# A change to a kernel

A Trainium2 kernel in raw Bass. Each change is traced through the code before it is run; then its result is given, and at the end why.

## The inputs

From the reference program:

~~~python
kernel_name = 'mk_recurrent_d1_jaxref_r4_f56dfe'
_drawn_inputs = setup_inputs
def setup_inputs(seed: int=0):
    np.random.seed(seed)
    _w = jnp.asarray
    def _L0_attn_setup():
        import jax, jax.numpy as jnp
        import numpy as np
        HEADS = 16
        key = jax.random.key(seed)
        ks = jax.random.split(key, 5)
        B, T, D = (2, 512, 512)
        s = 0.02
        return {'x': jax.random.normal(ks[0], (B, T, D), dtype=jnp.float32), 'Wq': jax.random.normal(ks[1], (D, D), dtype=jnp.float32) * s, 'Wk': jax.random.normal(ks[2], (D, D), dtype=jnp.float32) * s, 'Wv': jax.random.normal(ks[3], (D, D), dtype=jnp.float32) * s, 'Wo': jax.random.normal(ks[4], (D, D), dtype=jnp.float32) * s}
    _L0_attn_in = _L0_attn_setup()
    def _L0_ffn_setup():
        import jax, jax.numpy as jnp
        import numpy as np
        LN_EPS = 1e-05
        Q_EPS = 1e-05
        def ternary_quantize(w):
            scale = jnp.mean(jnp.abs(w))
            return jnp.clip(jnp.round(w / (scale + Q_EPS)), -1.0, 1.0)
        def layernorm(x, gamma, beta):
            mu = jnp.mean(x, axis=-1, keepdims=True)
            var = jnp.mean(jnp.square(x - mu), axis=-1, keepdims=True)
            return (x - mu) * jax.lax.rsqrt(var + LN_EPS) * gamma + beta
        key = jax.random.key(seed)
        k_x, k_w = jax.random.split(key)
        B, S, D_IN, D_OUT = (4, 512, 512, 512)
        x = jax.random.normal(k_x, (B, S, D_IN), dtype=jnp.float32)
        std = np.sqrt(2.0 / D_OUT).astype(np.float32)
        weight = jax.random.normal(k_w, (D_OUT, D_IN), dtype=jnp.float32) * std
        bias = jnp.zeros((D_OUT,), dtype=jnp.float32)
        ln_gamma = jnp.ones((D_IN,), dtype=jnp.float32)
        ln_beta = jnp.zeros((D_IN,), dtype=jnp.float32)
        return {'x': x, 'weight': weight, 'bias': bias, 'ln_gamma': ln_gamma, 'ln_beta': ln_beta}
    _L0_ffn_in = _L0_ffn_setup()
    _d = {'L0_attn_x': _L0_attn_in['x'], 'L0_attn_Wq': _L0_attn_in['Wq'], 'L0_attn_Wk': _L0_attn_in['Wk'], 'L0_attn_Wv': _L0_attn_in['Wv'], 'L0_attn_Wo': _L0_attn_in['Wo'], 'L0_ffn_weight': _L0_ffn_in['weight'], 'L0_ffn_bias': _L0_ffn_in['bias'], 'L0_ffn_ln_gamma': _L0_ffn_in['ln_gamma'], 'L0_ffn_ln_beta': _L0_ffn_in['ln_beta']}
    _x0 = _d['L0_attn_x']
    _d['L0_attn_x'] = jax.random.normal(jax.random.fold_in(jax.random.key(seed), 1), (2, 2048, 512), dtype=_x0.dtype)
    del _x0
    return _d
def setup_inputs(seed=0):
    import zlib
    import numpy as np
    out = dict(_drawn_inputs(seed))
    spreads = {'L0_ffn_bias': (0.0, 0.8), 'L0_ffn_ln_gamma': (1.0, 0.6), 'L0_ffn_ln_beta': (0.0, 0.8)}
    factors = {'L0_attn_Wq': 8.0, 'L0_attn_Wk': 8.0}
    for name, (base, spread) in spreads.items():
        noise = np.random.default_rng([zlib.crc32(name.encode()), seed]).standard_normal(out[name].shape)
        drawn = base * np.exp(spread * noise) if base else spread * noise
        out[name] = jnp.asarray(drawn.astype(out[name].dtype))
    for name, factor in factors.items():
        out[name] = (out[name] * factor).astype(out[name].dtype)
    return out
~~~

## The kernel

This version passes the check below. Parts that the changes do not touch are left out, as marked.

~~~python
from contextlib import ExitStack
import concourse.bass as bass
from concourse import mybir
F32 = mybir.dt.float32
F32R = mybir.dt.float32r
BF16 = mybir.dt.bfloat16
F16 = mybir.dt.float16
ACT = mybir.ActivationFunctionType
ALU = mybir.AluOpType
AX = mybir.AxisListType
P = 128
B, T, D, H = 2, 2048, 512, 16
DH = D // H
KT = D // P
HQ = P // DH
NQ = H // HQ
NQUAD = B * NQ
CW = 512
NCH = T // CW
CT = CW // P
NT = T // P
SCALE = float(T) ** -0.5
EPS = 1e-5
BIG = 1e30
STACK = 3 * DH
MROW = STACK
NSTEP = sum(CT * c + CT for c in range(NCH))
STEPS = [(c, j) for c in range(NCH) for j in range(CT * c + CT)]
NPAIR = HQ // 2
START = 8
# ... lines 31 to 96 left out
    parts = [(s, h, step_time(s)) for s in range(NSTEP) for h in range(HQ)]
# ... lines 98 to 126 left out
def build(nc, x, Wq, Wk, Wv, Wo, Wf, bias, gamma, beta, out):
    top = ExitStack()
    with top:
        def sem(name):
            return top.enter_context(nc.semaphore(name))
        def sbuf(stack, name, shape, dt):
            return stack.enter_context(nc.sbuf_tensor(name, shape, dt))
        def psum(stack, name, shape):
            return stack.enter_context(nc.psum_tensor(name, shape, F32))
        q_hi = nc.dram_tensor("q_hi", [B * D, T], F32).ap()
        q_lo = nc.dram_tensor("q_lo", [B * D, T], F32).ap()
        k_hi = nc.dram_tensor("k_hi", [B * D, T], F32).ap()
        k_lo = nc.dram_tensor("k_lo", [B * D, T], F32).ap()
        v_quad = nc.dram_tensor("v_quad", [NQUAD * P, NT * P], F32).ap()
        v_cum = nc.dram_tensor("v_cum", [B * D, T], F32).ap()
        m_rows = nc.dram_tensor("m_rows", [NQUAD * 2 * HQ, T // 2], F32).ap()
        gate = nc.dram_tensor("gate", [B * T, D], F32).ap()
        num_t = nc.dram_tensor("num_t", [B * D, T], F32).ap()
        l_rows = nc.dram_tensor("l_rows", [B * H, T], F32).ap()
        r_rows = nc.dram_tensor("r_rows", [B * H, T], F32).ap()
        ident = sbuf(top, "ident", [P, P], F32)
        ones = sbuf(top, "ones", [P, P], F32)
        pa = ExitStack()
# ... lines 150 to 165 stand in the diff
        cs = [sbuf(pa, f"cs{i}", [P, CW], F32) for i in range(NQ)]
        carry = sbuf(pa, "carry", [P, NQ], F32)
        zb = [sbuf(pa, f"zb{i}", [P, D], F32) for i in range(2)]
        gs = [sbuf(pa, f"gs{i}", [P, D], F32) for i in range(2)]
        bias_b = sbuf(pa, "bias_b", [P, D], F32)
        zeros = sbuf(pa, "zeros", [P, CW], F32)
# ... lines 172 to 183 stand in the diff
        pa.close()
        pc = ExitStack()
        Qs, Ks, Vs = [], [], []
        for i in range(2):
            Qs.append(sbuf(pc, f"Qs{i}", [P, HQ, T], F32R))
# ... lines 189 to 218 left out
        xr = [sbuf(pd, f"xr{i}", [P, CT, D], F32) for i in range(2)]
        gr = [sbuf(pd, f"gr{i}", [P, CT, D], F32) for i in range(2)]
        oo = [sbuf(pd, f"oo{i}", [P, CT, D], F32) for i in range(2)]
        sg = [sbuf(pd, f"sg{i}", [P, D], F32) for i in range(2)]
        psD = [psum(pd, f"psD{i}", [P, D]) for i in range(8)]
# ... lines 224 to 230 stand in the diff
        wlo_done = sem("wlo_done")
        wabs_done = sem("wabs_done")
        wtot_done = sem("wtot_done")
        wprep = sem("wprep")
        tern_done = sem("tern_done")
        wf_done = sem("wf_done")
        T_full = sem("T_full")
        V_full = sem("V_full")
        P_full = sem("P_full")
        ln_own = sem("ln_own")
# ... lines 241 to 250 stand in the diff
        lo_done = sem("lo_done")
        st_out = [sem(f"st_out{i}") for i in range(4)]
        vs_done = sem("vs_done")
        vs_out = sem("vs_out")
        cs_done = sem("cs_done")
        carry_done = sem("carry_done")
        cs_out = [sem(f"cs_out{i}") for i in range(NQ)]
        zb_done = sem("zb_done")
        gs_done = sem("gs_done")
        gs_out = [sem(f"gs_out{i}") for i in range(2)]
# ... lines 261 to 268 left out
        mx_done = sem("mx_done")
        mtop_done = sem("mtop_done")
        mrow_done = sem("mrow_done")
        mrow_in = sem("mrow_in")
        m0_out = sem("m0_out")
        e_in = [sem(f"e_in{i}") for i in range(2)]
        S_full = sem("S_full")
        exp_done = sem("exp_done")
# ... lines 277 to 279 left out
        pv_done = sem("pv_done")
        sel_done = sem("sel_done")
        later_done = sem("later_done")
        sum_done = sem("sum_done")
        L_full = sem("L_full")
        E_done = sem("E_done")
        sub_done = sem("sub_done")
        SE_done = sem("SE_done")
        NE_done = sem("NE_done")
        ost_done = sem("ost_done")
        lst_done = sem("lst_done")
# ... lines 291 to 304 left out
        sg_done = sem("sg_done")
        oo_done = sem("oo_done")
        oo_out = [sem(f"oo_out{i}") for i in range(2)]
        x_v = x.rearrange("b (c j p) d -> (b c) p j d", p=P, j=CT)
        out_v = out.rearrange("b (c j p) d -> (b c) p j d", p=P, j=CT)
# ... lines 310 to 320 stand in the diff
            for s in range(4):
                eng.wait_ge(st_out[s], START + NCHUNK * 2 * 32)
            eng.wait_ge(vs_out, START + NCHUNK * NQ * 16)
            for m in range(NQ):
                eng.wait_ge(cs_out[m], START + NCHUNK * 16)
# ... lines 326 to 332 stand in the diff
            for s in range(2):
                eng.wait_ge(ost_out[s], START + NQUAD * NCH // 2 * 16)
                eng.wait_ge(lst_out[s], START + NQUAD * NCH // 2 * 16)
            eng.wait_ge(L_full, START + NQUAD * NCH)
            eng.wait_ge(NE_done, START + NQUAD * NCH)
            eng.wait_ge(ost_done, START + NQUAD * NCH)
        def quads(body):
            for qn in range(NQUAD):
                body(qn, qn % 2, qn < NQUAD - 1, qn > 0)
        def numerators(b, c):
            return num_t[bass.ds(b * D, D), c * CW:(c + 1) * CW].rearrange("(k p) w -> p k w", p=P)
        all_banks = [bank[:] for bank in psM] + [bank[:] for bank in psS]
# ... lines 345 to 347 left out
        def weights(s, h):
            c, j = STEPS[s]
            return Pb[s % RING][:, h, :] if j else acc[c % 2][h // 2][:, h % 2, :]
        def batches(eng, body):
# ... lines 352 to 362 stand in the diff
                sp.dma_start(gam[:, k:k + 1], gamma.rearrange("(k p u) -> k p u", p=P, u=1)[k]).then_inc(bias_in, 16)
                sp.dma_start(bet[:, k:k + 1], beta.rearrange("(k p u) -> k p u", p=P, u=1)[k]).then_inc(bias_in, 16)
# ... lines 365 to 396 stand in the diff
                def heads(a):
                    return a[bass.ds(qn * P, P), cols].rearrange("(h d) t -> d h t", d=DH)
                into = (kq_low, kq_high)[half][par]
                for g, (qa, ka) in enumerate(((q_hi, k_hi), (q_lo, k_hi), (q_hi, k_lo))):
                    rows = slice(g * DH, (g + 1) * DH)
                    sp.dma_start(Qs[par][rows, :, cols].bitcast(F32), heads(qa)).then_inc(into, 16)
                    sp.dma_start(Ks[par][rows, :, cols].bitcast(F32), heads(ka)).then_inc(into, 16)
            def load_values(qn, par):
                sp.dma_start(Vs[par][:], v_quad[bass.ds(qn * P, P), :].rearrange("p (j n) -> p j n", n=P)).then_inc(v_in[par], 16)
            def store_maxima(m, half):
                e, cols = 2 * m + half, slice(half * T // 2, (half + 1) * T // 2)
# ... lines 408 to 413 left out
            def load_chunk(m, c):
                i, cols = c % 2, slice(c * CW, (c + 1) * CW)
# ... lines 416 to 495 left out
            def batch(b, more):
                if more:
                    denominators(b + 1)
                for c in range(NCH):
                    n = b * NCH + c
                    if c == 0:
                        sp.wait_ge(mul_done, START + n * KT)
                        spread(b, NCH - 1)
                        if more:
                            reciprocals(b + 1)
                    if more and c < NCH - 1:
                        sp.wait_ge(mul_done, START + (n + 1) * KT)
                        spread(b + 1, c)
                    sp.wait_ge(oo_done, START + (n + 1) * CT)
                    sp.dma_start(out_v[n], oo[c % 2][:]).then_inc(oo_out[c % 2], 16)
            batches(sp, batch)
            for s in range(2):
                sp.wait_ge(oo_out[s], START + NCHUNK // 2 * 16)
        @block.gpsimd
        def _(pool):
            g = nc.gpsimd
            g.memset(ones[:], 1.0).then_inc(const_a, 1)
            g.memset(zeros[:], 0.0).then_inc(const_a, 1)
            g.memset(mhalf[:], -0.5).then_inc(const_a, 1)
            pool.wait_ge(const_a, 3)
# ... lines 521 to 532 stand in the diff
            g.memset(negm[:], 0.0).then_inc(const_c, 1)
            pool.wait_ge(const_c, 2)
            g.affine_select(out=negm[:], in_=negm[:], compare_op=ALU.is_ge, fill=-BIG, base=CW - P,
                            pattern=[[-1, CW]], channel_multiplier=1).then_inc(const_c, 1)
# ... lines 537 to 545 left out
            def quad(qn, par, more, follows):
# ... lines 547 to 570 left out
                for gr, (c, j) in enumerate(GROUPS):
# ... lines 572 to 580 left out
                    if gr == FIRST[c] + (c > 0):
# ... lines 582 to 590 left out
                        g.tensor_tensor(E[i][:], later[:], E[i][:], ALU.mult).then_inc(NE_done, 1)
            quads(quad)
            with pool.Fori(0, B) as b:
                for c in range(NCH):
                    pool.wait_ge(ac_in[c], (b + 1) * 16)
                    pool.wait_ge(r_in[c], (b + 1) * H * 16)
                    for k in range(KT):
                        g.tensor_tensor(ac[c][:, k, :], ac[c][:, k, :], rb[c][:, k, :], ALU.mult).then_inc(mul_done, 1)
        @block.scalar
        def _(act):
            a = nc.scalar
# ... lines 602 to 649 stand in the diff
                    kind, m, *rest = ENTRIES[n]
                    if kind == "turn":
                        half, i = rest
                        act.wait_ge(M_full, n + 1)
                        if m > 0:
                            act.wait_ge((mrow_in, m0_out)[i], START + (2 * m + half - 1) * (HQ * 16, 16)[i])
                        a.mul(mrow[half][i][:], all_banks[max_bank(n)][0:HQ * HALF, 0:P], -1.0).then_inc(mrow_done, 1)
# ... lines 657 to 688 left out
            def high(n, c):
                act.wait_ge(D_full, START + (n - 1) * CT)
                for k in range(KT):
                    act.wait_ge(mul_done, START + n * KT + k + 1)
                    a.copy(ah[c % 2][:, k, :], ac[c][:, k, :]).then_inc(ah_done, 1)
# ... lines 694 to 699 left out
            def batch(b, more):
                for c in range(NCH):
                    n = b * NCH + c
                    follows = more or c < NCH - 1
                    if follows:
                        high(n + 1, (c + 1) % NCH)
                    if c == 0:
                        act.wait_ge(al_done, START + n * KT)
                        act.dma_start(ac[NCH - 1][:], numerators(b, NCH - 1)).then_inc(ac_in[NCH - 1], 16)
                    if more and c < NCH - 1:
                        act.wait_ge(al_done, START + (n + 1) * KT)
                        act.dma_start(ac[c][:], numerators(b + 1, c)).then_inc(ac_in[c], 16)
                    if follows:
                        act.wait_ge(oo_done, START + n * CT)
                        load_xg(n + 1, (c + 1) % NCH)
            batches(act, batch)
# ... lines 716 to 721 stand in the diff
            v.tensor_scalar(wsc[:, 0:1], psW[:, 0:1], 1.0 / (D * D), EPS, ALU.mult, ALU.add).then_inc(wprep, 1)
            dve.wait_ge(wprep, 1)
# ... lines 724 to 816 stand in the diff
                flat = mx[:].rearrange("p (h t) c -> p h (t c)", h=HQ)
                for n in entries:
                    kind, m, *rest = ENTRIES[n]
                    if kind == "bank":
# ... lines 821 to 823 left out
                        bank = all_banks[max_bank(n)]
                        if diagonal(segs[0]):
                            for z, (h, tile, k0, _) in enumerate(segs):
                                part = bank[:, z * w:(z + 1) * w]
                                slot = tile * MXC + k0 // CW
                                ins = v.tensor_tensor_reduce(out=part, in0=part, in1=negm[:, CW - w:], scale=1.0, scalar=-3e38,
                                                             op0=ALU.add, op1=ALU.max, accum_out=flat[:, h, slot:slot + 1])
                        else:
                            ins = v.tensor_reduce(flat[:, heads, slots], bank[:, 0:ns * w].rearrange("p (a b c) -> p a b c", a=nh, c=w),
# ... lines 833 to 877 left out
            def low(n, c):
                for k in range(KT):
                    dve.wait_ge(ah_done, n * KT + k + 1)
                    v.tensor_tensor(al[c % 2][:, k, :], ac[c][:, k, :], ah[c % 2][:, k, :].bitcast(F32), ALU.subtract).then_inc(al_done, 1)
            low(0, 0)
            def batch(b, more):
                for c in range(NCH):
                    n = b * NCH + c
                    if more or c < NCH - 1:
                        low(n + 1, (c + 1) % NCH)
                    if more and c == 0:
                        reciprocals(b + 1)
                    dve.wait_ge(xg_in[c % 2], (b * 2 + c // 2 + 1) * 32)
                    dve.wait_ge(oo_out[c % 2], START + (b * 2 + c // 2) * 16)
                    for j in range(CT):
                        dve.wait_ge(D_full, START + n * CT + j + 1)
                        v.tensor_tensor(sg[j % 2][:], psD[4 * (c % 2) + j][:], gr[c % 2][:, j, :], ALU.mult).then_inc(sg_done, 1)
                        dve.wait_ge(sg_done, START + n * CT + j + 1)
                        v.tensor_tensor(oo[c % 2][:, j, :], sg[j % 2][:], xr[c % 2][:, j, :], ALU.add).then_inc(oo_done, 1)
            batches(dve, batch)
        @block.tensor
# ... lines 899 to 985 stand in the diff
                for n in entries:
                    kind, m, *rest = ENTRIES[n]
                    bank, before = all_banks[max_bank(n)], used_before(n)
                    if before is not None and ENTRIES[before][0] == "bank":
                        pe.wait_ge(mx_done, START + banks_upto(before))
                    elif before is not None:
                        pe.wait_ge(mrow_done, START + turns_upto(before))
# ... lines 993 to 1003 left out
                    for z, (h, tile, k0, w) in enumerate(segs):
                        ins = t.matmul(bank[:, z * w:(z + 1) * w], Q[0:STACK, h, tile * P:(tile + 1) * P],
# ... lines 1006 to 1030 left out
            def quad(qn, par, more, follows):
                V = Vs[par]
# ... lines 1033 to 1119 left out
~~~

## The check

Each version is built for the chip and then run in the instruction-level simulator with its race detector on. The run must end, and the outputs must be finite and agree with the reference within bounds. A version can fail by a data race, a semaphore race, a deadlock, NaN or inf, wrong values, a read of memory that it has not written, or a refusal by the build. The simulator fills memory that was never written with NaN and refuses most reads of bytes that still belong to an earlier tile.

## Change 1, to the kernel above

~~~diff
--- before.py
+++ after.py
@@ -150,16 +150,12 @@
         w_hi = [sbuf(pa, f"w_hi{i}", [P, KT, D], F32R) for i in range(3)]
         w_lo = [sbuf(pa, f"w_lo{i}", [P, KT, D], F32R) for i in range(3)]
         wf_t = sbuf(pa, "wf_t", [P, KT, D], F32R)
-        xt = [sbuf(pa, f"xt{i}", [P, CT, D], F32) for i in range(2)]
+        xt = sbuf(pa, "xt", [P, CT, D], F32)
         xn = sbuf(pa, "xn", [P, CT, D], F32)
-        zn = sbuf(pa, "zn", [P, CT, D], F32)
-        staging = ExitStack()
-        w_stage = [sbuf(staging, f"w_stage{i}", [P, KT, D], F32) for i in range(4)]
-        staging.close()
-        odd = [sbuf(pa, f"{name}1", [P, KT, CW], F32R) for name in ("xh", "xl", "yh", "yl")]
-        even = [sbuf(pa, f"{name}0", [P, KT, CW], F32R) for name in ("xh", "xl", "yh", "yl")]
-        xh, xl, yh, yl = ([even[i], odd[i]] for i in range(4))
-        yf = [sbuf(pa, f"yf{i}", [P, CW], F32) for i in range(2)]
+        xh = [sbuf(pa, f"xh{i}", [P, KT, CW], F32R) for i in range(2)]
+        xl = [sbuf(pa, f"xl{i}", [P, KT, CW], F32R) for i in range(2)]
+        yh = sbuf(pa, "yh", [P, KT, CW], F32R)
+        yl = sbuf(pa, "yl", [P, KT, CW], F32R)
         st_hi = [sbuf(pa, f"st_hi{i}", [P, CW], F32R) for i in range(4)]
         st_lo = [sbuf(pa, f"st_lo{i}", [P, CW], F32R) for i in range(4)]
         vs = sbuf(pa, "vs", [P, CT, D], F32)
@@ -172,12 +168,15 @@
         gam = sbuf(pa, "gam", [P, KT], F32)
         bet = sbuf(pa, "bet", [P, KT], F32)
         stats = sbuf(pa, "stats", [P, CT, 6], F32)
-        mv = [sbuf(pa, f"mv{i}", [P, CT, 2], F32) for i in range(2)]
+        mv = sbuf(pa, "mv", [P, CT, 2], F32)
         ve = [sbuf(pa, f"ve{i}", [P, CT], F32) for i in range(2)]
-        rstd = [sbuf(pa, f"rstd{i}", [P, CT], F32) for i in range(2)]
+        rstd = sbuf(pa, "rstd", [P, CT], F32)
+        vr = sbuf(pa, "vr", [P, CT], F32)
+        r2 = [sbuf(pa, f"r2{i}", [P, CT], F32) for i in range(2)]
         mhalf = sbuf(pa, "mhalf", [P, CT], F32)
         wabs = sbuf(pa, "wabs", [P, 1], F32)
         wsc = sbuf(pa, "wsc", [P, 4], F32)
+        w_stage = [sbuf(pa, f"w_stage{i}", [P, KT, D], F32) for i in range(4)]
         psT = [psum(pa, f"psT{i}", [P, CW]) for i in range(4)]
         psP = [psum(pa, f"psP{i}", [P, CW]) for i in range(4)]
         psW = psT[3]
@@ -224,7 +223,7 @@
         pd.close()
         const_a = sem("const_a")
         bias_in = sem("bias_in")
-        xt_in = [sem(f"xt_in{i}") for i in range(2)]
+        xt_in = sem("xt_in")
         xt_used = sem("xt_used")
         w_in = [sem(f"w_in{i}") for i in range(4)]
         whi_done = sem("whi_done")
@@ -241,10 +240,12 @@
         dve_waited = sem("dve_waited")
         ve_done = sem("ve_done")
         rstd_done = sem("rstd_done")
-        zn_done = sem("zn_done")
+        vr_done = sem("vr_done")
         xh_done = sem("xh_done")
         xl_done = sem("xl_done")
-        yf_done = sem("yf_done")
+        bet_done = sem("bet_done")
+        B_full = sem("B_full")
+        bias_done = sem("bias_done")
         yh_done = sem("yh_done")
         yl_done = sem("yl_done")
         hi_done = sem("hi_done")
@@ -310,11 +311,10 @@
         gate_t = gate.rearrange("(n p) d -> n p d", p=P)
         gate_v = gate.rearrange("(n j p) d -> n p j d", p=P, j=CT)
         w_q, w_k, w_v, w_o, w_f = (w.rearrange("(k p) n -> p k n", p=P) for w in (Wq, Wk, Wv, Wo, Wf))
-        NTU = 2 * KT
-        NPU = 3 * KT + CT
+        AT_GATE, AT_KEYS, AT_VALUES, NPU = NQ, NQ + CT, 2 * NQ + CT, 2 * NQ + 2 * CT
         NCHUNK = B * NCH
         last_step = [STEPS.index((c, CT * c + CT - 1)) for c in range(NCH)]
-        credited = [mrow_done, m0_out, P_full, yl_done, yf_done, V_full, vs_out, gs_done, cs_done, zb_done, carry_done, ost_done, lst_done, L_full, mrow_in, pv_done, sum_done, sel_done, later_done, SE_done, NE_done, exp_done, mx_done, sub_done, oo_done, sg_done, E_done,
+        credited = [mrow_done, m0_out, P_full, yl_done, V_full, vs_out, gs_done, cs_done, zb_done, carry_done, ost_done, lst_done, L_full, mrow_in, pv_done, sum_done, sel_done, later_done, SE_done, NE_done, exp_done, mx_done, sub_done, oo_done, sg_done, E_done,
                     *st_out, *gs_out, *cs_out, *ost_out, *lst_out, *oo_out, mul_done, al_done, D_full]
         block = top.enter_context(nc.Block())
         def phase_a_over(eng):
@@ -326,7 +326,7 @@
             for s in range(2):
                 eng.wait_ge(gs_out[s], START + NCHUNK * (CT // 2) * 16)
             eng.wait_ge(carry_done, START + NCHUNK * NQ)
-            eng.wait_ge(T_full, KT + NCHUNK * NTU)
+            eng.wait_ge(T_full, KT + NCHUNK * KT)
             eng.wait_ge(V_full, START + NCHUNK * NQ)
             eng.wait_ge(P_full, START + NCHUNK * NPU)
         def attention_over(eng):
@@ -352,11 +352,16 @@
             with eng.Fori(0, B - 1) as b:
                 body(b, True)
             body(B - 1, False)
+        def turned(m, k):
+            return (KT if m else 0) + m * KT + k + 1
+        def chunks(body):
+            for n in range(NCHUNK):
+                body(n, n % NCH, n + 1 < NCHUNK)
         @block.sync
         def _(sp):
+            sp.dma_start(xt[:], x_v[0]).then_inc(xt_in, 16)
+            sp.dma_start(w_stage[1][:], w_q).then_inc(w_in[1], 16)
             sp.dma_start(w_stage[0][:], w_f).then_inc(w_in[0], 16)
-            sp.dma_start(xt[0][:], x_v[0]).then_inc(xt_in[0], 16)
-            sp.dma_start(w_stage[1][:], w_q).then_inc(w_in[1], 16)
             for s in credited:
                 sp.sem_inc(s, START)
             for k in range(KT):
@@ -365,32 +370,36 @@
             sp.dma_start(bias_b[:], bias.rearrange("(u n) -> u n", u=1).broadcast_to([P, D])).then_inc(bias_in, 16)
             sp.dma_start(w_stage[2][:], w_k).then_inc(w_in[2], 16)
             sp.dma_start(w_stage[3][:], w_v).then_inc(w_in[3], 16)
-            sp.dma_start(xt[1][:], x_v[1]).then_inc(xt_in[1], 16)
-            def batch(b, more):
-                for c in range(NCH):
-                    n = b * NCH + c
-                    if more or c < NCH - 2:
-                        sp.wait_ge(xt_used, n + 1)
-                        sp.dma_start(xt[c % 2][:], x_v[n + 2]).then_inc(xt_in[c % 2], 16)
-                    cols = slice(c * CW, (c + 1) * CW)
-                    for k in range(2 * NQ):
-                        hi, lo = (q_hi, q_lo) if k < NQ else (k_hi, k_lo)
-                        rows = bass.ds(b * D + (k % NQ) * P, P)
-                        sp.wait_ge(hi_done, n * 2 * NQ + k + 1)
-                        sp.dma_start(hi[rows, cols], st_hi[k % 4][:].bitcast(F32)).then_inc(st_out[k % 4], 16)
-                        sp.wait_ge(lo_done, n * 2 * NQ + k + 1)
-                        sp.dma_start(lo[rows, cols], st_lo[k % 4][:].bitcast(F32)).then_inc(st_out[k % 4], 16)
-                    sp.wait_ge(vs_done, (n + 1) * CT)
-                    for m in range(NQ):
-                        sp.dma_start(v_quad[bass.ds(b * D + m * P, P), cols].rearrange("p (j n) -> p j n", n=P),
-                                     vs[:, :, m * P:(m + 1) * P]).then_inc(vs_out, 16)
-                    for j in range(CT):
-                        sp.wait_ge(gs_done, START + n * CT + j + 1)
-                        sp.dma_start(gate_t[n * CT + j], gs[j % 2][:]).then_inc(gs_out[j % 2], 16)
-                    for m in range(NQ):
-                        sp.wait_ge(cs_done, START + n * NQ + m + 1)
-                        sp.dma_start(v_cum[bass.ds(b * D + m * P, P), cols], cs[m][:]).then_inc(cs_out[m], 16)
-            batches(sp, batch)
+            def load_x(n):
+                sp.wait_ge(xt_used, n)
+                sp.dma_start(xt[:], x_v[n]).then_inc(xt_in, 16)
+            load_x(1)
+            def chunk(n, c, ahead):
+                b, cols = n // NCH, slice(c * CW, (c + 1) * CW)
+                def store_parts(k):
+                    hi, lo = (q_hi, q_lo) if k < NQ else (k_hi, k_lo)
+                    rows = bass.ds(b * D + (k % NQ) * P, P)
+                    sp.wait_ge(hi_done, n * 2 * NQ + k + 1)
+                    sp.dma_start(hi[rows, cols], st_hi[k % 4][:].bitcast(F32)).then_inc(st_out[k % 4], 16)
+                    sp.wait_ge(lo_done, n * 2 * NQ + k + 1)
+                    sp.dma_start(lo[rows, cols], st_lo[k % 4][:].bitcast(F32)).then_inc(st_out[k % 4], 16)
+                for k in range(NQ):
+                    store_parts(k)
+                if n + 2 < NCHUNK:
+                    load_x(n + 2)
+                for j in range(CT):
+                    sp.wait_ge(gs_done, START + n * CT + j + 1)
+                    sp.dma_start(gate_t[n * CT + j], gs[j % 2][:]).then_inc(gs_out[j % 2], 16)
+                for k in range(NQ, 2 * NQ):
+                    store_parts(k)
+                sp.wait_ge(vs_done, (n + 1) * CT)
+                for m in range(NQ):
+                    sp.dma_start(v_quad[bass.ds(b * D + m * P, P), cols].rearrange("p (j n) -> p j n", n=P),
+                                 vs[:, :, m * P:(m + 1) * P]).then_inc(vs_out, 16)
+                for m in range(NQ):
+                    sp.wait_ge(cs_done, START + n * NQ + m + 1)
+                    sp.dma_start(v_cum[bass.ds(b * D + m * P, P), cols], cs[m][:]).then_inc(cs_out[m], 16)
+            chunks(chunk)
             phase_a_over(sp)
             def load_half(qn, par, half):
                 cols = slice(half * T // 2, (half + 1) * T // 2)
@@ -521,12 +530,22 @@
             g.affine_select(out=ident[:], in_=ones[:], compare_op=ALU.is_equal, fill=0.0, base=0,
                             pattern=[[1, P]], channel_multiplier=-1).then_inc(const_a, 1)
             pool.wait_ge(const_a, 4)
-            with pool.Fori(0, B) as b:
-                for c in range(NCH):
-                    n = b * NCH + c
-                    for i in range(2):
-                        pool.wait_ge(ve_done, 2 * n + i + 1)
-                        g.tensor_tensor(rstd[i][:], ve[i][:], mhalf[:], ALU.pow).then_inc(rstd_done, 1)
+            def powers(n):
+                for i, to in enumerate((rstd, r2[n % 2])):
+                    pool.wait_ge(ve_done, 2 * n + i + 1)
+                    g.tensor_tensor(to[:], ve[i][:], mhalf[:], ALU.pow).then_inc(rstd_done, 1)
+            def weight_low(i):
+                pool.wait_ge(whi_done, i + 1)
+                g.tensor_tensor(w_lo[i][:], w_stage[i + 1][:], w_hi[i][:].bitcast(F32), ALU.subtract).then_inc(wlo_done, 1)
+            powers(0)
+            pool.wait_ge(xt_used, 1)
+            weight_low(0)
+            pool.wait_ge(tern_done, KT)
+            weight_low(1)
+            powers(1)
+            weight_low(2)
+            for n in range(2, NCHUNK):
+                powers(n)
             phase_a_over(pool)
             g.memset(mx[:], 0.0).then_inc(const_c, 1)
             pool.wait_ge(const_c, 1)
@@ -602,48 +621,43 @@
             def weight_high(i):
                 act.wait_ge(w_in[i + 1], 16)
                 a.copy(w_hi[i][:], w_stage[i + 1][:]).then_inc(whi_done, 1)
+            def parts_high(m, k):
+                act.wait_ge(T_full, turned(m, k))
+                a.copy(xh[m % 2][:, k, :], psT[k % 2][:]).then_inc(xh_done, 1)
+                a.activation(yh[:, k, :], psT[k % 2][:], ACT.Identity, bias=zeros[:, 0:1], scale=gam[:, k:k + 1]).then_inc(yh_done, 1)
             weight_high(0)
-            for k in range(KT):
-                act.wait_ge(T_full, k + 1)
-                a.copy(wf_t[:, k, :], psT[k % 2][:]).then_inc(wf_done, 1)
-            def x_high(m, l, k):
-                act.wait_ge(T_full, KT + m * NTU + k + 1)
-                a.copy(xh[l % 2][:, k, :], psT[k % 2][:]).then_inc(xh_done, 1)
-            def y_whole(m, k):
-                act.wait_ge(T_full, KT + m * NTU + KT + k + 1)
-                act.wait_ge(yl_done, START + m * KT + max(0, k - 1))
-                a.activation(yf[k % 2][:], psT[k % 2][:], ACT.Identity, bias=bet[:, k:k + 1],
-                             scale=gam[:, k:k + 1]).then_inc(yf_done, 1)
-            for k in range(KT):
-                x_high(0, 0, k)
+            act.wait_ge(const_a, 4)
             act.wait_ge(bias_in, (2 * KT + 1) * 16)
             for k in range(KT):
-                y_whole(0, k)
+                parts_high(0, k)
             weight_high(1)
             weight_high(2)
-            def batch(b, more):
-                for c in range(NCH):
-                    n = b * NCH + c
-                    ahead = more or c < NCH - 1
-                    act.wait_ge(P_full, START + n * NPU)
-                    for k in range(2 * NQ):
-                        act.wait_ge(P_full, START + n * NPU + k + 1)
-                        act.wait_ge(st_out[k % 4], START + (n * 2 + k // 4) * 32)
-                        a.copy(st_hi[k % 4][:], psP[k % 4][:]).then_inc(hi_done, 1)
-                        if k >= NQ and ahead:
-                            x_high(n + 1, c + 1, k - NQ)
-                    act.wait_ge(vs_out, START + n * NQ * 16)
-                    act.wait_ge(V_full, START + n * NQ)
-                    for j in range(CT):
-                        act.wait_ge(P_full, START + n * NPU + 2 * NQ + j + 1)
-                        a.copy(vs[:, j, :], psP[j % 4][:]).then_inc(vs_done, 1)
-                        if ahead:
-                            y_whole(n + 1, j)
-                    for j in range(CT):
-                        act.wait_ge(zb_done, START + n * CT + j + 1)
-                        act.wait_ge(gs_out[j % 2], START + (n * (CT // 2) + j // 2) * 16)
-                        a.activation(gs[j % 2][:], zb[j % 2][:], ACT.Silu).then_inc(gs_done, 1)
-            batches(act, batch)
+            for k in range(KT):
+                a.activation(xh[1][:, k, 0:P], zeros[:, 0:P], ACT.Identity, bias=bet[:, k:k + 1], scale=1.0).then_inc(bet_done, 1)
+            for k in range(KT):
+                act.wait_ge(T_full, KT + k + 1)
+                a.copy(wf_t[:, k, :], psT[2 + k % 2][:]).then_inc(wf_done, 1)
+            def chunk(n, c, ahead):
+                def high(k):
+                    act.wait_ge(P_full, START + n * NPU + (k if k < NQ else AT_KEYS + k - NQ) + 1)
+                    act.wait_ge(st_out[k % 4], START + (n * 2 + k // 4) * 32)
+                    a.copy(st_hi[k % 4][:], psP[k % 4][:]).then_inc(hi_done, 1)
+                for k in range(NQ):
+                    high(k)
+                for j in range(CT):
+                    act.wait_ge(zb_done, START + n * CT + j + 1)
+                    act.wait_ge(gs_out[j % 2], START + (n * (CT // 2) + j // 2) * 16)
+                    a.activation(gs[j % 2][:], zb[j % 2][:], ACT.Silu).then_inc(gs_done, 1)
+                for k in range(KT):
+                    high(NQ + k)
+                    if ahead:
+                        parts_high(n + 1, k)
+                act.wait_ge(vs_out, START + n * NQ * 16)
+                act.wait_ge(V_full, START + n * NQ)
+                for j in range(CT):
+                    act.wait_ge(P_full, START + n * NPU + AT_VALUES + j + 1)
+                    a.copy(vs[:, j, :], psP[j % 4][:]).then_inc(vs_done, 1)
+            chunks(chunk)
             phase_a_over(act)
             def max_rows(entries):
                 for n in entries:
@@ -716,6 +730,37 @@
         @block.vector
         def _(dve):
             v = nc.vector
+            def moments(n):
+                own = n * 2 * CT
+                dve.wait_ge(xt_in, (n + 1) * 16)
+                for j in range(CT):
+                    v.bn_stats(stats[:, j, :], xt[:, j, :]).then_inc(ln_own, 1)
+                dve.wait_ge(ln_own, own + CT).then_inc(dve_waited, 1)
+                for j in range(CT):
+                    v.bn_aggr(mv[:, j, :], stats[:, j, :]).then_inc(ln_own, 1)
+                dve.wait_ge(ln_own, own + 2 * CT)
+                v.tensor_scalar(ve[0][:], mv[:, :, 1], EPS, None, ALU.add).then_inc(ve_done, 1)
+            def normal(n):
+                dve.wait_ge(rstd_done, 2 * n + 1)
+                if n:
+                    dve.wait_ge(T_full, turned(n - 1, KT - 1))
+                for j in range(CT):
+                    ins = v.tensor_scalar(xn[:, j, :], xt[:, j, :], mv[:, j, 0:1], rstd[:, j:j + 1], ALU.subtract, ALU.mult)
+                ins.then_inc(xt_used, 1)
+                v.tensor_tensor(vr[:], mv[:, :, 1], rstd[:], ALU.mult).then_inc(vr_done, 1)
+                dve.wait_ge(vr_done, 2 * n + 1)
+                v.tensor_tensor(vr[:], vr[:], rstd[:], ALU.mult).then_inc(vr_done, 1)
+                dve.wait_ge(vr_done, 2 * n + 2)
+                v.tensor_scalar(ve[1][:], vr[:], EPS, None, ALU.add).then_inc(ve_done, 1)
+            def parts_low(m, k):
+                dve.wait_ge(yh_done, m * KT + k + 1)
+                v.tensor_tensor(xl[m % 2][:, k, :], psT[k % 2][:], xh[m % 2][:, k, :].bitcast(F32), ALU.subtract).then_inc(xl_done, 1)
+                v.scalar_tensor_tensor(out=yl[:, k, :], in0=psT[k % 2][:], scalar=gam[:, k:k + 1], in1=yh[:, k, :].bitcast(F32),
+                                       op0=ALU.mult, op1=ALU.subtract).then_inc(yl_done, 1)
+            moments(0)
+            normal(0)
+            for k in range(KT):
+                parts_low(0, k)
             dve.wait_ge(w_in[0], 16)
             v.tensor_reduce(wabs[:], w_stage[0][:], AX.XY, ALU.add, apply_absolute_value=True).then_inc(wabs_done, 1)
             dve.wait_ge(wtot_done, 1)
@@ -724,93 +769,52 @@
             v.tensor_scalar(wsc[:, 1:2], wsc[:, 0:1], 0.5, None, ALU.mult).then_inc(wprep, 1)
             v.tensor_scalar(wsc[:, 2:3], wsc[:, 0:1], -0.5, None, ALU.mult).then_inc(wprep, 1)
             dve.wait_ge(wprep, 3)
-            v.tensor_scalar(zn[:], w_stage[0][:], wsc[:, 2:3], None, ALU.is_lt).then_inc(wprep, 1)
-            dve.wait_ge(wprep, 4)
             for k in range(KT):
-                v.scalar_tensor_tensor(out=vs[:, k, :], in0=w_stage[0][:, k, :], scalar=wsc[:, 1:2], in1=zn[:, k, :],
+                v.tensor_scalar(cs[k][:], w_stage[0][:, k, :], wsc[:, 2:3], None, ALU.is_lt).then_inc(wprep, 1)
+            for k in range(KT):
+                dve.wait_ge(wprep, 4 + k)
+                v.scalar_tensor_tensor(out=vs[:, k, :], in0=w_stage[0][:, k, :], scalar=wsc[:, 1:2], in1=cs[k][:],
                                        op0=ALU.is_gt, op1=ALU.subtract).then_inc(tern_done, 1)
-            dve.wait_ge(tern_done, KT)
-            def weight_low(i):
-                dve.wait_ge(whi_done, i + 1)
-                v.tensor_tensor(w_lo[i][:], w_stage[i + 1][:], w_hi[i][:].bitcast(F32), ALU.subtract).then_inc(wlo_done, 1)
-            def layernorm(n, i, src, dst, done, free):
-                own = (2 * n + i) * 2 * CT
+            for k in range(KT):
+                dve.wait_ge(bet_done, k + 1)
+                v.scalar_tensor_tensor(out=xl[1][:, k, 0:P], in0=ones[:], scalar=bet[:, k:k + 1], in1=xh[1][:, k, 0:P].bitcast(F32),
+                                       op0=ALU.mult, op1=ALU.subtract).then_inc(bet_done, 1)
+            def chunk(n, c, ahead):
+                def low(k):
+                    dve.wait_ge(hi_done, n * 2 * NQ + k + 1)
+                    v.tensor_tensor(st_lo[k % 4][:], psP[k % 4][:], st_hi[k % 4][:].bitcast(F32), ALU.subtract).then_inc(lo_done, 1)
+                if ahead:
+                    moments(n + 1)
+                low(0)
+                low(1)
+                if ahead:
+                    normal(n + 1)
+                low(2)
+                low(3)
+                if n == 0:
+                    dve.wait_ge(B_full, 1)
+                    v.tensor_tensor(bias_b[:], psT[2][:], bias_b[:], ALU.add).then_inc(bias_done, 1)
+                    dve.wait_ge(bias_done, 1)
+                dve.wait_ge(rstd_done, 2 * n + 2)
                 for j in range(CT):
-                    v.bn_stats(stats[:, j, :], src[:, j, :]).then_inc(ln_own, 1)
-                dve.wait_ge(ln_own, own + CT).then_inc(dve_waited, 1)
-                for j in range(CT):
-                    v.bn_aggr(mv[i][:, j, :], stats[:, j, :]).then_inc(ln_own, 1)
-                dve.wait_ge(ln_own, own + 2 * CT)
-                v.tensor_scalar(ve[i][:], mv[i][:, :, 1], EPS, None, ALU.add).then_inc(ve_done, 1)
-                dve.wait_ge(rstd_done, 2 * n + i + 1)
-                dve.wait_ge(T_full, free)
-                for j in range(CT):
-                    ins = v.tensor_scalar(dst[:, j, :], src[:, j, :], mv[i][:, j, 0:1], rstd[i][:, j:j + 1],
-                                          ALU.subtract, ALU.mult)
-                ins.then_inc(done, 1)
-            dve.wait_ge(const_a, 4)
-            def norm(b, l, i):
-                m = b * NCH + l
-                if i == 0:
-                    dve.wait_ge(xt_in[l % 2], (2 * b + l // 2 + 1) * 16)
-                    layernorm(m, 0, xt[l % 2], xn, xt_used, KT + m * NTU)
-                else:
-                    dve.wait_ge(xt_used, m + 1)
-                    layernorm(m, 1, xn, zn, zn_done, KT + m * NTU)
-            def x_low(m, l, k):
-                dve.wait_ge(xh_done, m * KT + k + 1)
-                v.tensor_tensor(xl[l % 2][:, k, :], psT[k % 2][:], xh[l % 2][:, k, :].bitcast(F32), ALU.subtract).then_inc(xl_done, 1)
-            def y_parts(m, l, k):
-                dve.wait_ge(yf_done, START + m * KT + k + 1)
-                v.tensor_copy(yh[l % 2][:, k, :], yf[k % 2][:]).then_inc(yh_done, 1)
-                dve.wait_ge(yh_done, m * KT + k + 1)
-                v.tensor_tensor(yl[l % 2][:, k, :], yf[k % 2][:], yh[l % 2][:, k, :].bitcast(F32), ALU.subtract).then_inc(yl_done, 1)
-            norm(0, 0, 0)
-            norm(0, 0, 1)
-            for k in range(KT):
-                x_low(0, 0, k)
-            weight_low(0)
-            for k in range(KT):
-                y_parts(0, 0, k)
-            weight_low(1)
-            weight_low(2)
-            dve.wait_ge(bias_in, (2 * KT + 1) * 16)
-            def batch(b, more):
-                for c in range(NCH):
-                    n = b * NCH + c
-                    def low(k):
-                        dve.wait_ge(hi_done, n * 2 * NQ + k + 1)
-                        v.tensor_tensor(st_lo[k % 4][:], psP[k % 4][:], st_hi[k % 4][:].bitcast(F32), ALU.subtract).then_inc(lo_done, 1)
-                    ahead = more or c < NCH - 1
+                    dve.wait_ge(P_full, START + n * NPU + AT_GATE + j + 1)
+                    dve.wait_ge(gs_done, START + n * CT + max(0, j - 1))
+                    v.scalar_tensor_tensor(out=zb[j % 2][:], in0=psP[j % 4][:], scalar=r2[n % 2][:, j:j + 1], in1=bias_b[:],
+                                           op0=ALU.mult, op1=ALU.add).then_inc(zb_done, 1)
+                for k in range(KT):
+                    low(NQ + k)
                     if ahead:
-                        norm(b, c + 1, 0)
-                    low(0)
-                    low(1)
-                    if ahead:
-                        norm(b, c + 1, 1)
-                    low(2)
-                    low(3)
-                    for k in range(KT):
-                        low(NQ + k)
-                        if ahead:
-                            x_low(n + 1, c + 1, k)
-                    if ahead:
-                        for k in range(KT):
-                            y_parts(n + 1, c + 1, k)
-                    for j in range(CT):
-                        dve.wait_ge(P_full, START + n * NPU + 3 * KT + j + 1)
-                        dve.wait_ge(gs_done, START + n * CT + max(0, j - 1))
-                        v.tensor_tensor(zb[j % 2][:], psP[j % 4][:], bias_b[:], ALU.add).then_inc(zb_done, 1)
-                    for m in range(NQ):
-                        dve.wait_ge(V_full, START + n * NQ + m + 1)
-                        dve.wait_ge(cs_out[m], START + n * 16)
-                        dve.wait_ge(carry_done, START + n * NQ)
-                        v.tensor_tensor_scan(cs[m][:], psT[2 + m % 2][:], zeros[:], 0.0 if c == 0 else carry[:, m:m + 1],
-                                             ALU.add, ALU.add).then_inc(cs_done, 1)
-                    for m in range(NQ):
-                        dve.wait_ge(cs_done, START + n * NQ + m + 1)
-                        v.tensor_copy(carry[:, m:m + 1], cs[m][:, CW - 1:CW]).then_inc(carry_done, 1)
-            batches(dve, batch)
+                        parts_low(n + 1, k)
+                for m in range(NQ):
+                    dve.wait_ge(V_full, START + n * NQ + m + 1)
+                    dve.wait_ge(cs_out[m], START + n * 16)
+                    dve.wait_ge(carry_done, START + n * NQ)
+                    v.tensor_tensor_scan(cs[m][:], psT[m % 2][:], zeros[:], 0.0 if c == 0 else carry[:, m:m + 1],
+                                         ALU.add, ALU.add).then_inc(cs_done, 1)
+                for m in range(NQ):
+                    dve.wait_ge(cs_done, START + n * NQ + m + 1)
+                    v.tensor_copy(carry[:, m:m + 1], cs[m][:, CW - 1:CW]).then_inc(carry_done, 1)
+            chunks(chunk)
             phase_a_over(dve)
             dve.wait_ge(const_c, FOR_MAXIMA)
             def maxima(entries):
@@ -899,87 +903,74 @@
         def _(pe):
             t = nc.tensor
             pe.wait_ge(const_a, 4)
-            pe.wait_ge(wabs_done, 1)
-            t.matmul(psW[:, 0:1], ones[:], wabs[:], start=True, stop=True).then_inc(wtot_done, 1)
-            pe.wait_ge(tern_done, KT)
-            for k in range(KT):
-                if k >= 2:
-                    pe.wait_ge(wf_done, k - 1)
-                for i in range(KT):
-                    ins = t.transpose(psT[k % 2][:, i * P:(i + 1) * P], vs[:, i, k * P:(k + 1) * P], ident[:])
-                ins.then_inc(T_full, 1)
-            pe.wait_ge(wf_done, KT)
             def transposes(bank, src, at, full):
                 for j in range(CT):
                     ins = t.transpose(psT[bank][:, j * P:(j + 1) * P], src[:, j, at * P:(at + 1) * P], ident[:])
                 ins.then_inc(full, 1)
             def turn_x(m, k):
                 pe.wait_ge(xt_used, m + 1)
-                if k < 2:
-                    pe.wait_ge(yf_done, START + m * KT + k - 1)
-                else:
-                    pe.wait_ge(xl_done, m * KT + k - 1)
+                if m:
+                    pe.wait_ge(cs_done, START + (m - 1) * NQ + min(k - 1, 0))
+                pe.wait_ge(yl_done, START + m * KT + k - 1)
                 transposes(k % 2, xn, k, T_full)
-            def turn_z(m, k):
-                pe.wait_ge(zn_done, m + 1)
-                if k < 2:
-                    pe.wait_ge(xl_done, m * KT + KT - 1 + k)
-                else:
-                    pe.wait_ge(yf_done, START + m * KT + k - 1)
-                transposes(k % 2, zn, k, T_full)
+            def gate_weights():
+                pe.wait_ge(tern_done, KT)
+                for k in range(KT):
+                    if k >= 2:
+                        pe.wait_ge(wf_done, k - 1)
+                    transposes(2 + k % 2, vs, k, T_full)
+                pe.wait_ge(wf_done, KT)
+                pe.wait_ge(bet_done, 2 * KT)
+                for i, part in enumerate((xh[1], xl[1])):
+                    for k in range(KT):
+                        ins = t.matmul(psT[2][:], part[:, k, 0:P], wf_t[:, k, :], start=(i + k == 0), stop=(i == 1 and k == KT - 1))
+                ins.then_inc(B_full, 1)
             for k in range(KT):
                 turn_x(0, k)
-            for k in range(KT):
-                turn_z(0, k)
-            def batch(b, more):
-                for c in range(NCH):
-                    n = b * NCH + c
-                    X, XL, Y, YL = xh[c % 2], xl[c % 2], yh[c % 2], yl[c % 2]
-                    ahead = more or c < NCH - 1
-                    pe.wait_ge(xl_done, (n + 1) * KT)
-                    for i in range(2):
-                        for m in range(NQ):
-                            if i == 0:
-                                pe.wait_ge(zb_done, START + (n - 1) * CT + m + 1)
-                            else:
-                                pe.wait_ge(lo_done, n * 2 * NQ + m + 1)
-                            cols = slice(m * P, (m + 1) * P)
-                            parts = [(w_hi[i], X), (w_hi[i], XL), (w_lo[i], X)]
-                            for a, (w, xx) in enumerate(parts):
-                                if a != 1:
-                                    pe.wait_ge((whi_done, None, wlo_done)[a], i + 1)
-                                for k in range(KT):
-                                    ins = t.matmul(psP[m][:], w[:, k, cols], xx[:, k, :], start=(a + k == 0),
-                                                   stop=(a == 2 and k == KT - 1))
-                            ins.then_inc(P_full, 1)
-                            if i and ahead:
-                                turn_x(n + 1, m)
-                    for j in range(CT):
-                        pe.wait_ge(lo_done, n * 2 * NQ + NQ + j + 1)
-                        cols = slice(j * P, (j + 1) * P)
-                        parts = [(X, w_hi[2]), (XL, w_hi[2]), (X, w_lo[2])]
-                        for a, (xx, w) in enumerate(parts):
-                            if a != 1:
-                                pe.wait_ge((whi_done, None, wlo_done)[a], 3)
-                            for k in range(KT):
-                                ins = t.matmul(psP[j][:], xx[:, k, cols], w[:, k, :], start=(a + k == 0),
-                                               stop=(a == 2 and k == KT - 1))
-                        ins.then_inc(P_full, 1)
-                        if ahead:
-                            turn_z(n + 1, j)
-                    pe.wait_ge(yl_done, START + (n + 1) * KT)
-                    for j in range(CT):
-                        pe.wait_ge(vs_done, n * CT + j + 1)
-                        cols = slice(j * P, (j + 1) * P)
-                        for a, yy in enumerate((Y, YL)):
-                            for k in range(KT):
-                                ins = t.matmul(psP[j][:], yy[:, k, cols], wf_t[:, k, :], start=(a + k == 0),
-                                               stop=(a == 1 and k == KT - 1))
-                        ins.then_inc(P_full, 1)
-                    for m in range(NQ):
+            def chunk(n, c, ahead):
+                X, XL = xh[n % 2], xl[n % 2]
+                def product(bank, parts, weights=None):
+                    for a, (left, right) in enumerate(parts):
+                        if n == 0 and weights is not None and a != 1:
+                            pe.wait_ge((whi_done, None, wlo_done)[a], weights + 1)
+                        for k in range(KT):
+                            ins = t.matmul(psP[bank][:], left(k), right(k), start=(a + k == 0),
+                                           stop=(a == len(parts) - 1 and k == KT - 1))
+                    ins.then_inc(P_full, 1)
+                def part(src, cols=slice(None)):
+                    return lambda k: src[:, k, cols]
+                for m in range(NQ):
+                    cols = slice(m * P, (m + 1) * P)
+                    pe.wait_ge(vs_done, (n - 1) * CT + m + 1) if n else pe.wait_ge(xl_done, KT)
+                    product(m, [(part(w_hi[0], cols), part(X)), (part(w_hi[0], cols), part(XL)), (part(w_lo[0], cols), part(X))], 0)
+                    if n == 0 and m == 1:
+                        pe.wait_ge(wabs_done, 1)
+                        t.matmul(psW[:, 0:1], ones[:], wabs[:], start=True, stop=True).then_inc(wtot_done, 1)
+                if n == 0:
+                    gate_weights()
+                pe.wait_ge(yl_done, START + (n + 1) * KT)
+                for j in range(CT):
+                    pe.wait_ge(lo_done, n * 2 * NQ + j + 1)
+                    cols = slice(j * P, (j + 1) * P)
+                    product(j, [(part(yh, cols), part(wf_t)), (part(yl, cols), part(wf_t))])
+                for m in range(NQ):
+                    pe.wait_ge(zb_done, START + n * CT + m + 1)
+                    cols = slice(m * P, (m + 1) * P)
+                    product(m, [(part(w_hi[1], cols), part(X)), (part(w_hi[1], cols), part(XL)), (part(w_lo[1], cols), part(X))], 1)
+                    if ahead:
+                        turn_x(n + 1, m)
+                for j in range(CT):
+                    pe.wait_ge(lo_done, n * 2 * NQ + NQ + j + 1)
+                    cols = slice(j * P, (j + 1) * P)
+                    product(j, [(part(X, cols), part(w_hi[2])), (part(XL, cols), part(w_hi[2])), (part(X, cols), part(w_lo[2]))], 2)
+                pe.wait_ge(vs_done, (n + 1) * CT)
+                for m in range(NQ):
+                    if m < 2:
+                        pe.wait_ge(yl_done, START + min(n + 2, NCHUNK) * KT - 1 + m)
+                    else:
                         pe.wait_ge(cs_done, START + n * NQ + m - 1)
-                        transposes(2 + m % 2, vs, m, V_full)
-            batches(pe, batch)
+                    transposes(m % 2, vs, m, V_full)
+            chunks(chunk)
             phase_a_over(pe)
             pe.wait_ge(const_c, FOR_MAXIMA)
             def max_scores(entries):
~~~

### Trace

1. Hunks in order:
- Buffers: `xt`, `yh`, `yl`, `mv`, `rstd` become single; `zn`, `yf` go; `vr`, `r2` appear; `w_stage` no longer shares bytes with `xh`/`xl`/`yh`/`yl`.
- Semaphores: `xt_in` is single; `vr_done`, `bet_done`, `B_full`, `bias_done` are new; `zn_done`, `yf_done` go. `NPU` becomes 2*4+2*4 = 16; the `T_full` total becomes KT + NCHUNK*KT.
- SP: loop unrolled, `load_x`, gate stores before key stores.
- Pool: `powers`, and `weight_low` moved here.
- ACT: `parts_high`, a `bet_done` loop into `xh[1]`, `wf_t` copies from psT[2..3].
- DVE: `moments`, `normal`, `parts_low`, ternary masks in `cs[k]`, a `bet_done` loop into `xl[1]`, bias update, gate scaled by `r2`.
- PE: `turn_x`, `gate_weights`, bias product in psT[2], order queries, gate, keys, values, V transposes in psT[0..1].

2. Space, since `w_stage` now stands alone. A [P,4,512] fp32 tile is 8192 B. ident/ones 1024; w_hi, w_lo 49152; wf_t, xt, xn 24576; xh, xl 32768; yh, yl 16384; st 16384; vs, cs 16384; zb, gs 8192; bias_b, zeros 4096; small tiles about 308; w_stage 32768. The total is 202036 B. The Trainium skill's SBUF page gives about 208 KiB usable. It fits with more than 10,000 B left.

3. `T_full`: x transposes for m=0 give 1..4, gate weights 5..8, m=1 gives 9..12. `turned(0,k)` = k+1 and `turned(1,k)` = 8+k+1; ACT waits `KT + k + 1` for `wf_t`. Last: turned(7,3) = 4+28+4 = 36 = KT + 8*KT. The counts agree.

4. `P_full` per chunk: queries 1..4, gate 5..8, keys 9..12, values 13..16. ACT uses k+1, then AT_KEYS=8 plus k-NQ+1, and AT_VALUES=12; DVE uses AT_GATE=4. Chunk 7 ends at START+128, which is `NCHUNK * NPU`. Consistent.

5. Could single `xt` be overwritten early? `load_x(1)` waits `xt_used` 1, incremented by the last of the four `xn` writes that read `xt`. DVE then waits `xt_in` 32. Middle trip: `load_x(4)` waits 4, raised by `normal(3)`. Only one load is in flight at a time, so the shared semaphore is unambiguous.

6. Could `mv`, `rstd` or `vr` be overwritten under a reader? `bn_aggr` of n+1 comes after `xt_in`, which follows `xt_used`, hence after the `xn` reads; the `vr` read of `mv` is waited by `vr_done`. Pool rewrites `rstd` after `ve_done` 2n+3, raised by `moments(n+1)`, later than all those reads. `vr` is rewritten after `rstd_done` 2n+3, which implies Pool took `ve[1]` of n, hence that its `vr` read ended. `r2[n%2]` is rewritten after `normal(n+2)`, beyond gate n, whose `zb_done` gated the keys of n and so the `hi_done` values DVE already awaited. These close.

7. PSUM banks. `turn_x(m,k)` waits `yl_done` START + 4m + k - 1; for k=2 that is START+4m+1, so `parts_low(m,0)` has finished with psT[0], and it itself waited on `yh_done`. k=0 of m=1 also waits `cs_done` START-1, harmless; the preceding chunk's scans are covered at m=2 by START+3 and, for k≥1, START+4. psT[3] holds `psW` until DVE reads it; `gate_weights` comes after `tern_done` 4. V transposes with m<2 wait for `yl_done` of n+1 at 3 and 4 of 4; the last chunk's min() gives 8*4-1. Closed.

8. Start-up cycle? PE `turn_x(0,0)` waits `xt_used` 1: DVE needs `rstd_done` 1, Pool needs `ve_done` 1, raised by `moments(0)`. Query products need `xl_done` 4, `whi_done` 1 and `wlo_done` 1; Pool gives the last after `xt_used` 1. `wtot_done` follows m=1 and `wabs_done`; DVE reaches that after `parts_low(0,3)`. Pool's `tern_done` 4 precedes `weight_low(1)`, used only by keys. `powers(1)` precedes `weight_low(2)`, used by values. No cycle.

9. Now `bet_done`. ACT writes `xh[1][:, k, 0:P]` for k=0..3, each with `.then_inc(bet_done, 1)`. DVE does, for k=0..3, `dve.wait_ge(bet_done, k + 1)`, reads `xh[1][:, k, 0:P]`, writes `xl[1]` and also `.then_inc(bet_done, 1)`. Two engines raise one semaphore, and the waits lie in the middle of its range. Does wait k+1 prove ACT's write k?
- k=0: wait 1 can only be ACT's first. Sound.
- k=1: wait 2. ACT's first plus DVE's own first is already 2, while ACT may still be writing `xh[1][:, 1, 0:P]`.
- k=2: wait 3 is met by one ACT increment and two from DVE.
- k=3: wait 4 is met by one and three.

10. Does another edge put ACT's four writes before this DVE loop? On ACT they follow `weight_high(2)`, which needs the load `w_in[3]`. DVE's last foreign wait is `wtot_done`; PE raises it after query products m=0 and 1, needing `xl_done`, `whi_done` 1 and `wlo_done` 1, plus `wabs_done`. `whi_done` 1 is ACT's first weight copy, before the bet writes. `w_in[0]` and the `wprep` waits involve no later ACT work. Nothing orders ACT's second, third or fourth write before the DVE reads. The engines run independent streams (the Trainium skill's architecture page), so likely timing gives no order.

11. PE's `pe.wait_ge(bet_done, 2 * KT)` asks for all eight, which needs both engines complete, so that wait is sound. The fault is only in DVE's waits 2 to 4. The `START` credits differ: there the total START+k needs both contributions. `bias_done`, `B_full`, `vr_done` and `wprep` each have one incrementing engine.

12. Bias update: psT[2] read after `B_full`, `bias_b` loaded before ACT's `bias_in` wait, an ancestor of everything here; the `r2` scaling matches a second normalisation folded into the gate. Values look right.

13. Forecast: the first fault met is the pair of incrementers on `bet_done`, where a wait can be satisfied by different increments; the unordered read of `xh[1]` is its consequence. The ambiguity sits in the code on every schedule, whichever engine is earlier, so a semaphore race is the expected report.

Verdict before the run: it fails with a semaphore race (chance of passing: 7 in 100).

### Result

The version failed with a semaphore race.

~~~text
SemaphoreRace: DVE (I-7098) waits for semaphore $125 bet_done >= 2, which can be met by Activation (I-3174) (incremented it to 2) and also by DVE (I-7096) (incremented it to 5): on hardware the wait may pass after either.
~~~

## Trying a fix

Step 9 found this fault. In the message, `bet_done >= 2` is the DVE wait at k=1; Activation I-3174 raised the count to 2, while DVE I-7096 raised it to 5. A repair can make DVE count all KT Activation increments before its own first one; PE's wait for `2 * KT` can then stay.

~~~diff
--- before.py
+++ after.py
@@ -776,6 +776,6 @@
                 v.scalar_tensor_tensor(out=vs[:, k, :], in0=w_stage[0][:, k, :], scalar=wsc[:, 1:2], in1=cs[k][:],
                                        op0=ALU.is_gt, op1=ALU.subtract).then_inc(tern_done, 1)
+            dve.wait_ge(bet_done, KT)
             for k in range(KT):
-                dve.wait_ge(bet_done, k + 1)
                 v.scalar_tensor_tensor(out=xl[1][:, k, 0:P], in0=ones[:], scalar=bet[:, k:k + 1], in1=xh[1][:, k, 0:P].bitcast(F32),
                                        op0=ALU.mult, op1=ALU.subtract).then_inc(bet_done, 1)
~~~

Before DVE's first increment only ACT can raise `bet_done`, so a count of 4 proves all four writes of `xh[1]`, and every DVE increment is ordered after that wait. PE still needs all eight. No cycle arises: ACT reaches those writes after weight loads and `parts_high(0, k)`, which DVE has already served. Space and totals are unchanged. The remaining risk is a second fault in the large rewrite that the first report hid. Chance of passing: 85 in 100.

The patched version passed the check.

The pass confirms the cause and the forecast; the patched version was not run on a chip. The patch cures the fault and adds more order than needed: DVE's first subtraction of `xh[1]` now waits for all four of ACT's writes, so their overlap is given up. Raising the wait inside the loop to `KT + k` would be another place to mend (not run), with the same order between ACT and DVE, and with each DVE subtraction also waiting for the one before it.

## Why change 1 failed

The rule behind the message: a wait is refused when an increment that it does not count can help to meet it, being ordered neither after the wait nor after the increments it counts. Here DVE's own increments can stand in for the increments of ACT that the wait means to count. Before the change nothing here needed protection: no `bet_done` existed, and ACT applied `bet` itself in `y_whole`. On a chip harm is possible (not run): engines run independent streams, and no edge orders ACT's writes for k=1 to 3 before the DVE reads of the same k. DVE could subtract old bytes, making `xl[1]` and then `bias_b` wrong.

The trace in hindsight. The forecast was right. Step 9 decided it, step 10 showed that no other edge orders the pair, and step 11 rightly cleared PE's wait for 8. The recount agrees: 202036 B in step 2, `turned(7,3)` = 36 in step 3, START+128 in step 4. The patched version, which differs only in where DVE waits on `bet_done` and for what count, settles for the simulator the doubts on space, PSUM order, deadlock and values, among them "Values look right" in step 12, which had been asserted without a full derivation.

To carry over. When a change adds a semaphore that two engines increment, list for each wait which increments can reach its value. A wait for the full total is sound here, but a wait inside the range proves that the intended engine's write is done only if the other engine's increments that it does not count cannot help to meet it, or are ordered after that wait or after the increments it counts.
